# GAT and MoE kernel: the graph-phase software pipeline gets new lags on the Pool, scalar, vector and tensor engines and a new per-tick order on the scalar, vector and tensor engines, with one more stage

A Trainium2 kernel in raw Bass, reviewed for correctness before it was run.

## The reference

~~~python
import numpy as np
import jax
import jax.numpy as jnp
def _softmax(x, axis=-1):
    return jax.nn.softmax(x, axis=axis)
def _gelu(x):
    return jax.nn.gelu(x, approximate=True)
def _silu(x):
    return jax.nn.silu(x)
def _sigmoid(x):
    return jax.nn.sigmoid(x)
def _layernorm(x, axis=-1, eps=1e-05):
    m = jnp.mean(x, axis=axis, keepdims=True)
    v = jnp.var(x, axis=axis, keepdims=True)
    return (x - m) / jnp.sqrt(v + eps)
def _scatter_add(tgt, idx, src, axis=0):
    return tgt.at[idx].add(src)
def _segment_sum(src, seg, n):
    return jax.ops.segment_sum(src, seg, n)
kernel_name = 'mk_adj_ffn_d1_adj_r2_494dba'
def setup_inputs(seed: int=0):
    np.random.seed(seed)
    _w = jnp.asarray
    def _rec_inputs():
        import jax
        import jax.numpy as jnp
        _gk = jax.random.key(seed)
        x = -0.0002928 + 1 * jax.random.normal(jax.random.fold_in(_gk, 1), (32, 256, 256), jnp.float32)
        _a = jax.random.bernoulli(jax.random.fold_in(_gk, 2), 0.0625, (32, 256, 256))
        adj = _a.astype(jnp.int32)
        return (x, adj)
    x, adj = _rec_inputs()
    def _L0_gnn_setup():
        import jax, jax.numpy as jnp
        import numpy as np
        NEG_SLOPE = 0.2
        key = jax.random.key(seed)
        k1, k2, k3, k4, k5 = jax.random.split(key, 5)
        B, N, H = (8, 512, 256)
        node_features = jax.random.normal(k1, (B, N, H), dtype=jnp.float32)
        adjacency_matrix = jax.random.randint(k2, (B, N, N), 0, 2, dtype=jnp.int32)
        scale = 1.0 / np.sqrt(2 * H)
        attn_w_src = jax.random.uniform(k3, (H,), jnp.float32, -scale, scale)
        attn_w_dst = jax.random.uniform(k4, (H,), jnp.float32, -scale, scale)
        attn_b = jax.random.uniform(k5, (1,), jnp.float32, -scale, scale)
        return {'node_features': node_features, 'adjacency_matrix': adjacency_matrix, 'attn_w_src': attn_w_src, 'attn_w_dst': attn_w_dst, 'attn_b': attn_b}
    _L0_gnn_all = _L0_gnn_setup()
    _L0_gnn_in = {k: v for k, v in _L0_gnn_all.items() if k in ('attn_w_src', 'attn_w_dst', 'attn_b')}
    del _L0_gnn_all
    def _L0_ffn_setup():
        import jax, jax.numpy as jnp
        import numpy as np
        H = 256
        FF = 4 * H
        E = 8
        K = 2
        B, S = (4, 2048)
        key = jax.random.key(seed)
        ks = jax.random.split(key, 4)
        s = 0.02
        return {'x': jax.random.normal(ks[0], (B, S, H), dtype=jnp.float32), 'Wg': jax.random.normal(ks[1], (H, E), dtype=jnp.float32) * s, 'bg': jnp.zeros((E,), dtype=jnp.float32), 'W1': jax.random.normal(ks[2], (E, H, FF), dtype=jnp.float32) * s, 'b1': jnp.zeros((E, FF), dtype=jnp.float32), 'W2': jax.random.normal(ks[3], (E, FF, H), dtype=jnp.float32) * s, 'b2': jnp.zeros((E, H), dtype=jnp.float32)}
    _L0_ffn_all = _L0_ffn_setup()
    _L0_ffn_in = {k: v for k, v in _L0_ffn_all.items() if k in ('Wg', 'bg', 'W1', 'b1', 'W2', 'b2')}
    del _L0_ffn_all
    return {'x': x, 'adj': adj, 'L0_gnn_attn_w_src': _L0_gnn_in['attn_w_src'], 'L0_gnn_attn_w_dst': _L0_gnn_in['attn_w_dst'], 'L0_gnn_attn_b': _L0_gnn_in['attn_b'], 'L0_ffn_Wg': _L0_ffn_in['Wg'], 'L0_ffn_bg': _L0_ffn_in['bg'], 'L0_ffn_W1': _L0_ffn_in['W1'], 'L0_ffn_b1': _L0_ffn_in['b1'], 'L0_ffn_W2': _L0_ffn_in['W2'], 'L0_ffn_b2': _L0_ffn_in['b2']}
def reference(x, adj, L0_gnn_attn_w_src, L0_gnn_attn_w_dst, L0_gnn_attn_b, L0_ffn_Wg, L0_ffn_bg, L0_ffn_W1, L0_ffn_b1, L0_ffn_W2, L0_ffn_b2):
    import jax
    import jax.numpy as jnp
    def _L0_gnn_ref(node_features, adjacency_matrix, attn_w_src, attn_w_dst, attn_b):
        import jax, jax.numpy as jnp
        import numpy as np
        NEG_SLOPE = 0.2
        B, N, H = node_features.shape
        s_src = jnp.einsum('bnh,h->bn', node_features, attn_w_src)
        s_dst = jnp.einsum('bnh,h->bn', node_features, attn_w_dst)
        scores = s_src[:, :, None] + s_dst[:, None, :] + attn_b[0]
        scores = jax.nn.leaky_relu(scores, negative_slope=NEG_SLOPE)
        adj = adjacency_matrix.astype(jnp.float32) + jnp.eye(N, dtype=jnp.float32)[None]
        scores = jnp.where(adj == 0, -jnp.inf, scores)
        attn = jax.nn.softmax(scores, axis=-1)
        return jnp.einsum('bij,bjh->bih', attn, node_features)
    def _L0_ffn_ref(x, Wg, bg, W1, b1, W2, b2):
        import jax, jax.numpy as jnp
        import numpy as np
        H = 256
        FF = 4 * H
        E = 8
        K = 2
        B, S = (4, 2048)
        logits = x @ Wg + bg
        w, idx = jax.lax.top_k(logits, K)
        w = jax.nn.softmax(w, axis=-1)
        h = jax.nn.silu(jnp.einsum('bsh,ehf->ebsf', x, W1) + b1[:, None, None, :])
        y = jnp.einsum('ebsf,efh->ebsh', h, W2) + b2[:, None, None, :]
        comb = jnp.einsum('bske,bsk->ebs', jax.nn.one_hot(idx, E, dtype=x.dtype), w)
        return jnp.einsum('ebsh,ebs->bsh', y, comb)
    x = x + _L0_gnn_ref(_layernorm(x, axis=-1), adj, L0_gnn_attn_w_src, L0_gnn_attn_w_dst, L0_gnn_attn_b)
    x = x + _L0_ffn_ref(_layernorm(x, axis=-1), L0_ffn_Wg, L0_ffn_bg, L0_ffn_W1, L0_ffn_b1, L0_ffn_W2, L0_ffn_b2)
    return x
_drawn_inputs = setup_inputs
def setup_inputs(seed=0):
    import zlib
    import numpy as np
    out = dict(_drawn_inputs(seed))
    spreads = {'L0_ffn_bg': (0.0, 0.1), 'L0_ffn_b1': (0.0, 0.35), 'L0_ffn_b2': (0.0, 0.1)}
    factors = {}
    for name, (base, spread) in spreads.items():
        noise = np.random.default_rng([zlib.crc32(name.encode()), seed]).standard_normal(out[name].shape)
        drawn = base * np.exp(spread * noise) if base else spread * noise
        out[name] = jnp.asarray(drawn.astype(out[name].dtype))
    for name, factor in factors.items():
        out[name] = (out[name] * factor).astype(out[name].dtype)
    return out
~~~

## The kernel before

This version passed the check below.

Parts that the change does not touch are left out, as marked.

~~~python
from contextlib import ExitStack
import concourse.bass as bass
from concourse import mybir
F32 = mybir.dt.float32
F16 = mybir.dt.float16
BF16 = mybir.dt.bfloat16
I32 = mybir.dt.int32
ALU = mybir.AluOpType
ACT = mybir.ActivationFunctionType
AX = mybir.AxisListType
P = 128
GRAPHS = 32
N = 256
H = 256
E = 8
FF = 1024
RB = N // P
KT = H // P
FT = FF // P
TOKENS = GRAPHS * N
TRASH = P
TILE = 256
SUB = TILE // P
TILES = (2 * TOKENS) // TILE + E - 1
REGION = TOKENS + TILE
NULL_BASE = E * REGION
WORDS = H + 4
EPS = 1e-5
SLOPE = 0.2
BIG = 1e30
WSCALE = 256.0
U = 8
BATCH = 4
COLS = BATCH * RB
HALF = KT * FF
STAGES = 45
class At:
    def __init__(self, unit, m, o):
        self.unit, self.m, self.o = unit, m, o
        self.i = unit * m + o
    def back(self, n):
        return At(self.unit, self.m, self.o - n)
    def slot(self, n):
        return self.o % n
    def turn(self, n):
        return (self.unit // n) * self.m + self.o // n
    def within(self, n):
        return not isinstance(self.i, int) or 0 <= self.i < n
    def past(self, n):
        return not isinstance(self.i, int) or self.i >= n
def capped(value, n):
    return min(value, n) if isinstance(value, int) else value
def build_gat_moe(nc, x, adj, w_src, w_dst, attn_b, w_gate, b_gate, w1, b1, w2, b2, out):
    rows = nc.dram_tensor("expert_rows", [NULL_BASE + TILE, WORDS], F32, kind="Internal").ap()
    x_rows = x.rearrange("g (r p) h -> g p r h", p=P)
    adj_rows = adj.rearrange("g (r p) n -> g p r n", p=P)
    out_rows = out[0:TOKENS, :].rearrange("(g r p) h -> g p r h", r=RB, p=P)
    w1_rows = w1.rearrange("e (k p) f -> e p k f", p=P)
    w2_rows = w2.rearrange("e (t p) h -> e p t h", p=P)
    ctx = ExitStack()
    with ctx:
        def sb(name, shape, dt):
            return ctx.enter_context(nc.sbuf_tensor(name, shape, dt))[tuple(slice(0, n) for n in shape)]
        def sem(name):
            return ctx.enter_context(nc.semaphore(name))
        ctx.enter_context(nc.allow_non_contiguous_dma(reason="a few small vectors"))
        ctx.enter_context(nc.allow_low_precision(reason="places are whole numbers below 2^24"))
        W = sb("W", [P, E * 4 * HALF], F16)
        arena_at = [4 * 4 * HALF]
        def arena(words, dt=F32):
# ... lines 71 to 73 left out
            v = W[:, a:a + 2 * words]
            return v if dt == F16 else v.bitcast(dt)
        xb = [arena(RB * H).rearrange("p (r h) -> p r h", r=RB) for _ in range(8)]
        adjb = [arena(RB * N, I32).rearrange("p (r n) -> p r n", r=RB) for _ in range(4)]
# ... lines 78 to 168 left out
        bank = [ctx.enter_context(nc.psum_tensor(f"bank{i}", [P, 512], F32)) for i in range(4)]
        o_ps = ctx.enter_context(nc.psum_tensor("o_ps", [P, RB, 512], F32))
        bank += [None, None] + [ctx.enter_context(nc.psum_tensor(f"bank{i}", [P, 512], F32)) for i in (6, 7)]
# ... lines 172 to 204 left out
        ad_ready = sem("ad_ready")
        ad_copied = sem("ad_copied")
        diag_ready = sem("diag_ready")
        mask_ready = sem("mask_ready")
# ... lines 209 to 219 left out
        logits_ready = sem("logits_ready")
        logits_copied = sem("logits_copied")
        choose_steps = sem("choose_steps")
        prefix_ready = sem("prefix_ready")
# ... lines 224 to 247 left out
        CONSTS = 23
        CHOOSE = 13
        PLACE = 12
        PLAN = 18
        def ticks(eng, tick):
            for k in range(2 * U):
                tick(At(U, k // U, k % U))
            with eng.Fori(2, GRAPHS // U) as m:
                for k in range(U):
                    tick(At(U, m, k))
            for k in range(GRAPHS, STAGES):
                tick(At(U, k // U, k % U))
        SPLIT_STEPS = 2 * ((E - 2 + 1) // 2) + 1
        TURNS = (TILES - SPLIT_STEPS) // 2 - 1
# ... lines 262 to 274 left out
        def _(sp):
# ... lines 276 to 295 left out
            def load_w(q):
                if q >= 2:
                    sp.wait_ge(w_lo, q - 1)
                src = w1_rows if q % 2 == 0 else w2_rows
                sp.dma_start(stage[q % 2][:, :].rearrange("p (k f) -> p k f", k=KT if q % 2 == 0 else FT),
                             src[q // 2]).then_inc(w_in[q % 2], 16)
            load_x(At(U, 0, 0))
# ... lines 303 to 314 left out
            def tick(k):
                store_x2(k.back(9))
                if not (isinstance(k.i, int) and k.i == 1):
                    load_adj(k.back(1))
                if not (isinstance(k.i, int) and k.i == 0):
                    load_x(k)
                if isinstance(k.i, int) and k.i == U - 1:
                    load_w(0)
                    load_w(1)
                    sp.wait_ge(vconst_done, 1)
                    sp.dma_start(out[TOKENS:TOKENS + TRASH, :], template[:, 0, 0:H]).then_inc(trash_zeroed, 16)
                if isinstance(k.i, int) and k.i == GRAPHS + 2:
                    sp.wait_ge(const_steps, CONSTS)
                    sp.dma_start(rows[NULL_BASE:NULL_BASE + TILE, :].rearrange("(s p) w -> p s w", p=P),
# ... lines 329 to 340 left out
            def step(t):
                if t.within(TILES):
# ... lines 343 to 350 left out
                    sp.dma_start(xr[t.slot(2)][:, :, :],
                                 rows[bass.ds(base, TILE), :].rearrange("(s p) w -> p s w", p=P))\
                        .then_inc(xr_in[t.slot(2)], 16)
                if isinstance(t.i, int) and t.i < E - 2:
                    load_w(2 * (t.i + 2))
                    load_w(2 * (t.i + 2) + 1)
            steps(sp, step)
        @block.gpsimd
        def _(pool):
# ... lines 360 to 391 left out
            const(nc.gpsimd.iota(rowbuf[:, :, H:H + 1].bitcast(I32), pattern=[[P, 2 * COLS], [0, 1]],
                                 base=-2 * BATCH * N, channel_multiplier=1))
            pool.wait_ge(vconst_done, 1)
            const(nc.gpsimd.iota(template[:, 0, H:H + 1].bitcast(I32), pattern=[[0, 1]], base=TOKENS,
# ... lines 396 to 399 left out
            def root1(g):
                if g.within(GRAPHS):
# ... lines 402 to 411 left out
                    nc.gpsimd.tensor_tensor(rstd1[g.slot(2)][:, :], var1[:, :], minus_half[:, :], ALU.pow)\
                        .then_inc(root1_steps, 1)
            def root2(g):
                if g.within(GRAPHS):
                    pool.wait_ge(stats2_steps, 4 * (g.i + 1))
                    if g.past(1):
                        pool.wait_ge(root2_steps, 2 * g.i)
                    settle(pool, "pool")
                    nc.gpsimd.tensor_tensor(var2[:, :], mv2[g.slot(2)][:, :, 1], eps[:, :], ALU.add)\
                        .then_inc(root2_steps, 1)
                    pool.wait_ge(root2_steps, 2 * g.i + 1)
                    if g.past(2):
                        pool.wait_ge(xn_ready, 2 * (g.i - 1))
                    settle(pool, "pool")
                    nc.gpsimd.tensor_tensor(rstd2[g.slot(2)][:, :], var2[:, :], minus_half[:, :], ALU.pow)\
                        .then_inc(root2_steps, 1)
            def scatter(g):
                if g.within(GRAPHS):
                    pool.wait_ge(xn_ready, 2 * (g.i + 1))
                    pool.wait_ge(place_steps, PLACE * (g.turn(BATCH) + 1))
                    settle(pool, "pool")
                    for r in range(RB):
                        c = RB * g.slot(8) + r
                        for places in (slot_1, slot_2):
                            nc.gpsimd.indirect_dma_start(rows, bass.IndirectOffsetOnAxis(ap=places[:, c:c + 1], axis=0),
                                                         rowbuf[:, c, :], None).then_inc(scatter_done[g.slot(8)], 16)
            def free(g):
                if g.within(GRAPHS - 8):
                    pool.wait_ge(scatter_done[g.slot(8)], 64 * (g.turn(8) + 1))
                    pool.sem_inc(rows_free, 1)
            def tick(k):
                free(k.back(14))
                scatter(k.back(13))
                root1(k)
                root2(k.back(5))
            pool.sem_inc(rows_free, 8)
            ticks(pool, tick)
            for i, s in enumerate(x2_stored):
                pool.wait_ge(s, 16 * GRAPHS // 4)
            pool.wait_ge(trash_zeroed, 16)
            def step(t):
                v = t.back(2)
                if v.within(TILES):
                    pool.wait_ge(yout_ready, 2 * (v.i + 1))
                    pool.wait_ge(tok_copied, v.i + 1)
                    settle(pool, "pool")
                    for s in range(SUB):
                        nc.gpsimd.indirect_dma_start(
                            out, bass.IndirectOffsetOnAxis(ap=place_tok[v.slot(2)][:, s:s + 1], axis=0),
                            yout[v.slot(2)][:, s, :], None, compute_op=ALU.add).then_inc(added, 16)
                        pool.wait_ge(added, 16 * (SUB * v.i + s + 1))
                        settle(pool, "pool")
                if t.within(TILES):
                    pool.wait_ge(xr_in[t.slot(2)], 16 * (t.turn(2) + 1))
                    settle(pool, "pool")
                    nc.gpsimd.tensor_copy(place_tok[t.slot(2)][:, :], xr[t.slot(2)][:, :, H].bitcast(I32))\
                        .then_inc(tok_copied, 1)
            steps(pool, step)
        @block.scalar
        def _(sc):
            nc_act = nc.scalar.activation
            def exps(g):
                if g.within(GRAPHS):
                    sc.wait_ge(rowmax_steps, 5 * (g.i + 1))
                    if g.past(2):
                        sc.wait_ge(probs_turned, g.i - 1)
# ... lines 478 to 491 left out
            def copy_nfT(g):
                if g.within(GRAPHS):
# ... lines 494 to 496 left out
                    nc_act(nfT[g.slot(2)], nfT_ps, ACT.Copy).then_inc(nfT_copied, 1)
            def copy_probsT(g):
                if g.within(GRAPHS):
                    sc.wait_ge(probs_turned, g.i + 1)
                    if g.past(2):
                        sc.wait_ge(attn_ready, g.i - 1)
                    nc_act(probsT[g.slot(2)], probsT_ps, ACT.Copy).then_inc(probsT_ready, 1)
            def normalise2(g):
                if g.within(GRAPHS):
                    sc.wait_ge(shift2_ready, g.i + 1)
                    sc.wait_ge(rows_free, g.i + 1)
                    p = g.slot(2)
                    for r in range(RB):
                        nc_act(rowbuf[:, RB * g.slot(8) + r, 0:H], x2[g.slot(4)][:, r, :], ACT.Identity,
                               bias=shift2[p][:, r:r + 1], scale=rstd2[p][:, r:r + 1]).then_inc(xn_ready, 1)
            def copy_xnT(g):
                if g.within(GRAPHS):
                    sc.wait_ge(xnT_ready, g.i + 1)
                    if g.past(2):
                        sc.wait_ge(logits_ready, g.i - 1)
                    nc_act(xnT[g.slot(2)], xnT_ps, ACT.Copy).then_inc(xnT_copied, 1)
            def gate(b):
                sc.wait_ge(choose_steps, CHOOSE * (b + 1))
                nc_act(gate_e[:, :], gate_e[:, :], ACT.Exp).then_inc(gate_exp, 1)
            def split_hi(q):
                sc.wait_ge(w_in[q % 2], 16 * (q // 2 + 1))
                if q // 2 >= 4:
                    sc.wait_ge(plan_steps, PLAN)
                    for s in x2_stored:
                        sc.wait_ge(s, 16 * GRAPHS // 4)
                a = w_at(q // 2, 2 * (q % 2))
                nc_act(W[:, a:a + HALF], stage[q % 2][:, :], ACT.Copy, scale=WSCALE).then_inc(w_hi, 1)
            def tick(k):
                exps(k.back(3))
                normalise2(k.back(6))
                normalise(k.back(1))
                b = k.back(12)
                if k.o % BATCH == 0 and b.within(GRAPHS):
                    gate(b.turn(BATCH))
                copy_probsT(k.back(4))
                copy_nfT(k.back(1))
                copy_xnT(k.back(6))
            sc.wait_ge(const_steps, 3)
            nc_act(gate_e[:, 0:1], ones[:, 0:1], ACT.Exp).then_inc(passed["act"], 1)
            sc.wait_ge(passed["act"], 1)
            ticks(sc, tick)
            for q in range(4):
                split_hi(q)
            def x_hi(t):
                if t.within(TILES):
                    sc.wait_ge(xT_ready, t.i + 1)
                    if t.past(2):
                        sc.wait_ge(hidden_ready, 4 * (t.i - 1))
                    nc_act(xTh[t.slot(2)][:, :, :], xT_ps, ACT.Copy).then_inc(xT_hi, 1)
            def silu(t):
                if t.within(TILES):
                    e = sc.value_load(tile_expert[0:1, bass.ds(t.i, 1)], min_val=0, max_val=E - 1)
                    for j in range(4):
                        sc.wait_ge(hidden_ready, 4 * t.i + j + 1)
                        if j > 1 or t.past(1):
                            sc.wait_ge(parts_steps, 2 * (4 * t.i + j - 1))
                        settle(sc, "act")
                        for f in range(2):
                            ins = nc_act(act[j % 2][:, f, :], h_ps[j][:, f, :], ACT.Silu,
                                         bias=b1T[:, bass.ds(e * FT + 2 * j + f, 1)], scale=1.0 / WSCALE)
                        ins.then_inc(silu_ready, 1)
            def weigh(t):
                if t.within(TILES):
                    sc.wait_ge(ysum_ready, t.i + 1)
                    sc.wait_ge(weight_steps, 2 * (t.i + 1))
                    if t.past(2):
                        sc.wait_ge(added, 32 * (t.i - 1))
                    for s in range(SUB):
# ... lines 570 to 575 left out
            def step(t):
                weigh(t.back(2))
                silu(t)
                x_hi(t.back(-1))
                if isinstance(t.i, int) and t.i < E - 2:
                    split_hi(2 * (t.i + 2))
                    split_hi(2 * (t.i + 2) + 1)
            steps(sc, step)
        @block.vector
        def _(dve):
# ... lines 586 to 595 left out
            def stats1(g):
                if g.within(GRAPHS):
                    dve.wait_ge(x_in[g.slot(8)], 16 * (g.turn(8) + 1))
                    if g.past(1):
                        dve.wait_ge(stats1_steps, 4 * g.i)
# ... lines 601 to 607 left out
                    for r in range(RB):
                        v.bn_aggr(mv1[g.slot(2)][:, r, :], stat1[:, r, :]).then_inc(stats1_steps, 1)
            def stats2(g):
                if g.within(GRAPHS):
                    dve.wait_ge(x2_steps, 3 * (g.i + 1))
# ... lines 613 to 621 left out
                    for r in range(RB):
                        v.bn_aggr(mv2[g.slot(2)][:, r, :], stat2[:, r, :]).then_inc(stats2_steps, 1)
            def shifts1(g):
                if g.within(GRAPHS):
                    dve.wait_ge(root1_steps, 2 * (g.i + 1))
# ... lines 627 to 629 left out
                    v.scalar_tensor_tensor(out=shift1[p][:, :], in0=mv1[p][:, :, 0], scalar=-1.0, in1=rstd1[p][:, :],
                                           op0=ALU.mult, op1=ALU.mult).then_inc(shift1_ready, 1)
            def shifts2(g):
                if g.within(GRAPHS):
                    dve.wait_ge(root2_steps, 2 * (g.i + 1))
# ... lines 635 to 639 left out
            def mask(g):
                if g.within(GRAPHS):
                    dve.wait_ge(adj_in[g.slot(4)], 16 * (g.turn(4) + 1))
                    if g.past(2):
                        dve.wait_ge(scores_ready, g.i - 1)
                    v.tensor_tensor(noedge[g.slot(2)], adjb[g.slot(4)], minus_eye[:, :, :], ALU.is_equal)\
                        .then_inc(mask_ready, 1)
            def copy_ad(g):
                if g.within(GRAPHS):
                    dve.wait_ge(ad_ready, g.i + 1)
                    v.tensor_tensor(ad[g.slot(2)][:, :, :], ad_ps, ad_bias[:, :, :], ALU.add).then_inc(ad_copied, 1)
            def spread(g):
                if g.within(GRAPHS):
                    dve.wait_ge(ad_copied, g.i + 1)
                    if g.past(2):
                        dve.wait_ge(scores_ready, g.i - 1)
# ... lines 656 to 658 left out
            def row_max(g):
                if g.within(GRAPHS):
                    a = ad[g.slot(2)][:, :, 0]
                    done = 5 * g.i
                    dve.wait_ge(ad_copied, g.i + 1)
                    dve.wait_ge(scores_ready, g.i + 1)
                    v.tensor_reduce(rmax[:, :], s_ps, AX.X, ALU.max).then_inc(rowmax_steps, 1)
# ... lines 666 to 680 left out
            def join(g):
                if g.within(GRAPHS):
                    dve.wait_ge(exp_ready, 4 * (g.i + 1))
                    p = g.slot(2)
                    v.tensor_tensor(e1[p], e1[p], e2[p], ALU.max).then_inc(probs_ready, 1)
            def residual(g):
                if g.within(GRAPHS):
                    dve.wait_ge(attn_ready, g.i + 1)
# ... lines 689 to 693 left out
                    if g.past(4):
                        dve.wait_ge(x2_stored[g.slot(4)], 16 * g.turn(4))
                        dve.wait_ge(xn_ready, 2 * (g.i - 3))
                    for r in range(RB):
                        v.scalar_tensor_tensor(out=x2[g.slot(4)][:, r, :], in0=o_ps[:, r, 0:H], scalar=rinv[:, r:r + 1],
                                               in1=xb[g.slot(8)][:, r, :], op0=ALU.mult, op1=ALU.add)\
                            .then_inc(x2_steps, 1)
            def copy_logits(g):
                if g.within(GRAPHS):
                    dve.wait_ge(logits_ready, g.i + 1)
                    c = RB * g.slot(BATCH)
                    v.tensor_tensor(lg[:, c:c + RB, :], lg_ps, bg_sb[:, :, :], ALU.add).then_inc(logits_copied, 1)
            def over_experts(a):
                return a.unsqueeze(2).to_broadcast((P, COLS, E))
            def choose(b):
                flat = lambda t: t[:, :, :].rearrange("p c e -> p (c e)")
                done = CHOOSE * b
                dve.wait_ge(logits_copied, BATCH * (b + 1))
                v.tensor_reduce(top1[:, :], lg[:, :, :], AX.X, ALU.max).then_inc(choose_steps, 1)
                yield
# ... lines 714 to 751 left out
            def place(b, half):
# ... lines 753 to 755 left out
                    dve.wait_ge(place_steps, done + n)
                dve.wait_ge(prefix_ready, b + 1)
                dve.wait_ge(choose_steps, CHOOSE * (b + 1))
                v.tensor_tensor(slot_f[:, :, :], pre_ps, free_at[:, :].unsqueeze(1).to_broadcast((P, COLS, E)),
                                ALU.add).then_inc(place_steps, 1)
                dve.wait_ge(gate_exp, b + 1)
                v.tensor_scalar(gate_w1[:, :], gate_e[:, :], 1.0, None, ALU.add).then_inc(place_steps, 1)
                after(1)
                v.tensor_tensor(slot_s[0][:, :, :], slot_f[:, :, :], first[:, :, :], ALU.mult)\
                    .then_inc(place_steps, 1)
                v.tensor_tensor(slot_s[1][:, :, :], slot_f[:, :, :], second[:, :, :], ALU.mult)\
                    .then_inc(place_steps, 1)
                after(2)
                v.reciprocal(gate_w1[:, :], gate_w1[:, :]).then_inc(place_steps, 1)
                after(4)
                v.tensor_reduce(slot_1[:, mine], slot_s[0][:, :, :], AX.X, ALU.add).then_inc(place_steps, 1)
                v.tensor_reduce(slot_2[:, mine], slot_s[1][:, :, :], AX.X, ALU.add).then_inc(place_steps, 1)
                after(5)
                v.tensor_tensor(rowbuf[:, mine, H + 1], gate_e[:, :], gate_w1[:, :], ALU.mult)\
                    .then_inc(place_steps, 1)
                v.tensor_tensor(free_at[:, :], tot_ps, free_at[:, :], ALU.add).then_inc(place_steps, 1)
                v.tensor_copy(rowbuf[:, mine, H + 3], rank1[:, :]).then_inc(place_steps, 1)
                v.tensor_scalar(rowbuf[:, mine, H].bitcast(I32), rowbuf[:, mine, H].bitcast(I32),
                                2 * BATCH * N, None, ALU.add).then_inc(place_steps, 1)
                after(8)
                v.tensor_tensor(rowbuf[:, mine, H + 2], gate_w1[:, :], rowbuf[:, mine, H + 1], ALU.subtract)\
                    .then_inc(place_steps, 1)
                after(PLACE)
            def go_on(steps):
                next(steps, None)
            def tick(k):
                b = k.back(11)
                choice = choose(b.turn(BATCH)) if k.o % BATCH == 3 and b.within(GRAPHS) else iter(())
                peak, first_norm = row_max(k.back(3)), stats1(k)
                second_norm, sum_up_x2 = stats2(k.back(5)), residual(k.back(5))
                copy_logits(k.back(8))
                go_on(peak)
                go_on(choice)
                go_on(first_norm)
                go_on(choice)
                go_on(peak)
                shifts2(k.back(6))
                shifts1(k.back(1))
                go_on(peak)
                go_on(choice)
                go_on(first_norm)
                go_on(peak)
                go_on(choice)
                copy_ad(k.back(2))
                go_on(sum_up_x2)
                go_on(choice)
                spread(k.back(2))
                go_on(choice)
                go_on(sum_up_x2)
                go_on(choice)
                mask(k.back(1))
                go_on(choice)
                go_on(second_norm)
                go_on(choice)
                join(k.back(3))
                go_on(choice)
                go_on(second_norm)
                for _ in choice:
                    pass
                b = k.back(12)
                if k.o % BATCH == 0 and b.within(GRAPHS):
                    place(b.turn(BATCH), (b.o // BATCH) % 2)
            ticks(dve, tick)
            n = [0]
            def link(ins):
                n[0] += 1
                ins.then_inc(plan_steps, 1)
                dve.wait_ge(plan_steps, n[0])
            def over_tiles(a, width):
                return a.unsqueeze(1).to_broadcast((P, TILES, width))
            link(v.tensor_copy(region_end[:, :], free_at[:, :]))
            link(v.tensor_tensor(tiles_f[:, :], free_at[:, :], coef[:, 0:E], ALU.subtract))
            link(v.tensor_scalar(cnt_i[:, :], tiles_f[:, :], float(TILE - 1), None, ALU.add))
            link(v.tensor_scalar(tiles_i[:, :], cnt_i[:, :], TILE.bit_length() - 1, None, ALU.logical_shift_right))
            link(v.tensor_scalar(tiles_f[:, :], tiles_i[:, :], 1.0, None, ALU.max))
            link(v.tensor_tensor_scan(tile_end[:, :], ones[:, 0:E], tiles_f[:, :], 0.0, ALU.mult, ALU.add))
            link(v.tensor_tensor(tiles_f[:, :], tile_end[:, :], tiles_f[:, :], ALU.subtract))
            link(v.scalar_tensor_tensor(out=coef[:, 0:E], in0=tiles_f[:, :], scalar=-float(TILE), in1=coef[:, 0:E],
                                        op0=ALU.mult, op1=ALU.add))
            link(v.memset(coef[:, E:E + 1], 1e6))
            link(v.tensor_tensor(past[:, :, 0:E], over_tiles(tile_end[:, :], E),
                                 tile_no[:, :].unsqueeze(2).to_broadcast((P, TILES, E)), ALU.is_le))
            link(v.tensor_reduce(tile_e[:, :], past[:, :, 0:E], AX.X, ALU.add))
            link(v.tensor_scalar(tile_rank[:, :], tile_e[:, :], -1.0, float(E), ALU.mult, ALU.add))
            link(v.tensor_scalar(tile_expert[:, :], tile_e[:, :], float(E - 1), None, ALU.min))
            link(v.tensor_tensor(past[:, :, :], over_tiles(expert_no[:, :], E + 1),
                                 tile_e[:, :].unsqueeze(2).to_broadcast((P, TILES, E + 1)), ALU.is_equal))
            link(v.tensor_tensor(past[:, :, :], past[:, :, :], over_tiles(coef[:, :], E + 1), ALU.mult))
            link(v.tensor_reduce(tile_b[:, :], past[:, :, :], AX.X, ALU.add))
            link(v.scalar_tensor_tensor(out=tile_b[:, :], in0=tile_no[:, :], scalar=float(TILE), in1=tile_b[:, :],
                                        op0=ALU.mult, op1=ALU.add))
            link(v.tensor_scalar(tile_base[:, :], tile_b[:, :], float(NULL_BASE), None, ALU.min))
# ... lines 853 to 886 left out
            def weights(t):
                if t.within(TILES):
                    r = xr[t.slot(2)]
                    dve.wait_ge(xr_in[t.slot(2)], 16 * (t.turn(2) + 1))
                    if t.past(1):
                        dve.wait_ge(weight_steps, 2 * t.i)
# ... lines 893 to 901 left out
            def step(t):
# ... lines 903 to 905 left out
                weights(t)
                if isinstance(t.i, int) and t.i < E - 2:
                    split_lo(2 * (t.i + 2))
                    split_lo(2 * (t.i + 2) + 1)
            steps(dve, step)
        @block.tensor
        def _(pe):
            mm, tp = nc.tensor.matmul, nc.tensor.transpose
            pe.wait_ge(const_steps, CONSTS)
            pe.wait_ge(vectors_in, 16 * 8)
            tp(b1T_ps, b1_rows[:, :], ident[0:E * FT, 0:E * FT]).then_inc(b1_turned, 1)
            def turn_nf(g):
                if g.within(GRAPHS):
                    pe.wait_ge(nf_ready, 2 * (g.i + 1))
                    if g.past(1):
                        pe.wait_ge(nfT_copied, g.i)
                    for r in range(RB):
                        for k in range(KT):
                            ins = tp(nfT_ps[:, k, r * P:(r + 1) * P], nf[g.slot(4)][:, r, k * P:(k + 1) * P],
                                     ident[:, :])
                    ins.then_inc(nfT_ready, 1)
            def attend(g):
                if g.within(GRAPHS):
                    pe.wait_ge(probsT_ready, g.i + 1)
                    if g.past(1):
                        pe.wait_ge(x2_steps, 3 * g.i)
                    for r in range(RB):
                        for j in range(RB):
                            ins = mm(o_ps[:, r, 0:H + 1], probsT[g.slot(2)][:, j, r * P:(r + 1) * P],
                                     nf[g.slot(4)][:, j, 0:H + 1], start=(j == 0), stop=(j == RB - 1))
                    ins.then_inc(attn_ready, 1)
            def node_scores(g):
                if g.within(GRAPHS):
                    pe.wait_ge(nfT_copied, g.i + 1)
                    if g.past(1):
                        pe.wait_ge(ad_copied, g.i)
                    if g.past(6):
                        pe.wait_ge(logits_copied, g.i - 5)
                    for r in range(RB):
                        for k in range(KT):
                            ins = mm(ad_ps[:, r, :], nfT[g.slot(2)][:, k, r * P:(r + 1) * P], w_sd[:, k, :],
                                     start=(k == 0), stop=(k == KT - 1))
                    ins.then_inc(ad_ready, 1)
            def edge_scores(g):
                if g.within(GRAPHS):
                    pe.wait_ge(diag_ready, g.i + 1)
                    pe.wait_ge(mask_ready, g.i + 1)
                    if g.past(1):
                        pe.wait_ge(exp_ready, 4 * g.i)
                    for j in range(RB):
                        mm(s_ps[:, :, j * P:(j + 1) * P], ones[:, :],
                           diag[g.slot(2)][:, j, :].unsqueeze(1).to_broadcast((P, RB, P)), start=(j == 0), stop=False)
                    mm(s_ps, minus_big[:, :], noedge[g.slot(2)], start=False, stop=True).then_inc(scores_ready, 1)
            def turn_probs(g):
                if g.within(GRAPHS):
                    pe.wait_ge(probs_ready, g.i + 1)
                    if g.past(1):
                        pe.wait_ge(probsT_ready, g.i)
                    for r in range(RB):
                        for j in range(RB):
                            ins = tp(probsT_ps[:, j, r * P:(r + 1) * P], e1[g.slot(2)][:, r, j * P:(j + 1) * P],
                                     ident[:, :])
                    ins.then_inc(probs_turned, 1)
            def turn_xn(g):
                if g.within(GRAPHS):
                    pe.wait_ge(xn_ready, 2 * (g.i + 1))
                    if g.past(1):
                        pe.wait_ge(xnT_copied, g.i)
                    for r in range(RB):
                        for k in range(KT):
                            ins = tp(xnT_ps[:, k, r * P:(r + 1) * P],
                                     rowbuf[:, RB * g.slot(8) + r, k * P:(k + 1) * P], ident[:, :])
                    ins.then_inc(xnT_ready, 1)
            def gate_logits(g):
                if g.within(GRAPHS):
                    pe.wait_ge(xnT_copied, g.i + 1)
                    pe.wait_ge(ad_copied, capped(g.i + 6, GRAPHS))
                    if g.past(1):
                        pe.wait_ge(logits_copied, g.i)
                    for r in range(RB):
                        for k in range(KT):
                            ins = mm(lg_ps[:, r, :], xnT[g.slot(2)][:, k, r * P:(r + 1) * P], wg_sb[:, k, :],
                                     start=(k == 0), stop=(k == KT - 1))
                    ins.then_inc(logits_ready, 1)
            def count(b):
                pe.wait_ge(choose_steps, CHOOSE * (b + 1))
                mm(pre_ps, before[:, :], sel[:, :, :], start=True, stop=False)
                for c in range(COLS - 1):
                    mm(pre_ps[:, c + 1:COLS, :], ones_bf[:, :],
                       sel[:, c:c + 1, :].to_broadcast((P, COLS - 1 - c, E)), start=False, stop=(c == COLS - 2))
                for c in range(COLS):
                    ins = mm(tot_ps, ones_bf[:, :], sel[:, c, :], start=(c == 0), stop=(c == COLS - 1))
                ins.then_inc(prefix_ready, 1)
            def tick(k):
                attend(k.back(5))
                node_scores(k.back(2))
                turn_probs(k.back(4))
                turn_nf(k.back(1))
                edge_scores(k.back(2))
                turn_xn(k.back(6))
                b = k.back(12)
                if k.o % BATCH == 0 and b.within(GRAPHS):
                    count(b.turn(BATCH))
                gate_logits(k.back(7))
            ticks(pe, tick)
            def turn_x(t):
                if t.within(TILES):
                    pe.wait_ge(xr_in[t.slot(2)], 16 * (t.turn(2) + 1))
                    if t.past(1):
                        pe.wait_ge(xT_lo, t.i)
                    for s in range(SUB):
                        for k in range(KT):
                            ins = tp(xT_ps[:, k, s * P:(s + 1) * P], xr[t.slot(2)][:, s, k * P:(k + 1) * P],
                                     ident[:, :])
                    ins.then_inc(xT_ready, 1)
            def hidden(t):
                if t.within(TILES):
                    e = pe.value_load(tile_expert[0:1, bass.ds(t.i, 1)], min_val=0, max_val=E - 1)
                    pe.wait_ge(xT_lo, t.i + 1)
                    if isinstance(t.i, int) and t.i < E:
                        pe.wait_ge(w_lo, 2 * (t.i + 1))
                    for j in range(4):
                        if t.past(1):
                            pe.wait_ge(silu_ready, 4 * (t.i - 1) + j + 1)
                        settle(pe, "pe")
                        for f in (2 * j, 2 * j + 1):
                            n = 0
                            for k in range(KT):
                                for part, xT in ((0, xTh), (0, xTl), (1, xTh)):
                                    at = (part * HALF + k * FF + f * P)
                                    ins = mm(h_ps[j][:, f % 2, :], W[:, bass.ds(e * (4 * HALF) + at, P)],
                                             xT[t.slot(2)][:, k, :], start=(n == 0), stop=(n == 5))
                                    n += 1
                        ins.then_inc(hidden_ready, 1)
            def result(t):
# ... lines 1041 to 1062 left out
_INS = ["x", "adj", "L0_gnn_attn_w_src", "L0_gnn_attn_w_dst", "L0_gnn_attn_b", "L0_ffn_Wg", "L0_ffn_bg",
        "L0_ffn_W1", "L0_ffn_b1", "L0_ffn_W2", "L0_ffn_b2"]
def kernel(**inputs):
# ... lines 1066 to 1071 left out
    for name in _INS:
        a = _np.ascontiguousarray(inputs[name])
        arrays[f"in_{name}_dram"] = a
        args.append(nc.dram_tensor(f"in_{name}_dram", a.shape, _mybir.dt.from_np(a.dtype), kind="ExternalInput").ap())
    out = nc.dram_tensor("out_0_dram", (TOKENS + TRASH, H), F32, kind="ExternalOutput").ap()
# ... lines 1077 to 1080 left out
~~~

## The change

The graph phase runs as a skewed pipeline in which tick `k` handles a different graph at each step. The change moves the residual, second norm, gate logits, choice and scatter steps later by one or two ticks and raises `STAGES` to 46. Inside each tick it reorders ScalarE, VectorE and TensorE so that work whose inputs come from the previous tick goes first and the links of dependent chains are spaced by independent work. The waits that guard the score and logit PSUM areas are shifted to match the new lags.

~~~diff
--- before.py
+++ after.py
@@ -32,9 +32,9 @@
 U = 8
 BATCH = 4
 COLS = BATCH * RB
 HALF = KT * FF
-STAGES = 45
+STAGES = 46
 class At:
     def __init__(self, unit, m, o):
         self.unit, self.m, self.o = unit, m, o
         self.i = unit * m + o
@@ -439,12 +439,12 @@
                 if g.within(GRAPHS - 8):
                     pool.wait_ge(scatter_done[g.slot(8)], 64 * (g.turn(8) + 1))
                     pool.sem_inc(rows_free, 1)
             def tick(k):
-                free(k.back(14))
-                scatter(k.back(13))
+                free(k.back(15))
+                scatter(k.back(14))
                 root1(k)
-                root2(k.back(5))
+                root2(k.back(6))
             pool.sem_inc(rows_free, 8)
             ticks(pool, tick)
             for i, s in enumerate(x2_stored):
                 pool.wait_ge(s, 16 * GRAPHS // 4)
@@ -527,16 +527,16 @@
                 a = w_at(q // 2, 2 * (q % 2))
                 nc_act(W[:, a:a + HALF], stage[q % 2][:, :], ACT.Copy, scale=WSCALE).then_inc(w_hi, 1)
             def tick(k):
                 exps(k.back(3))
-                normalise2(k.back(6))
+                b = k.back(13)
+                if k.o % BATCH == 1 and b.within(GRAPHS):
+                    gate(b.turn(BATCH))
+                copy_xnT(k.back(8))
+                copy_probsT(k.back(4))
                 normalise(k.back(1))
-                b = k.back(12)
-                if k.o % BATCH == 0 and b.within(GRAPHS):
-                    gate(b.turn(BATCH))
-                copy_probsT(k.back(4))
+                normalise2(k.back(7))
                 copy_nfT(k.back(1))
-                copy_xnT(k.back(6))
             sc.wait_ge(const_steps, 3)
             nc_act(gate_e[:, 0:1], ones[:, 0:1], ACT.Exp).then_inc(passed["act"], 1)
             sc.wait_ge(passed["act"], 1)
             ticks(sc, tick)
@@ -783,43 +783,40 @@
                 after(PLACE)
             def go_on(steps):
                 next(steps, None)
             def tick(k):
-                b = k.back(11)
-                choice = choose(b.turn(BATCH)) if k.o % BATCH == 3 and b.within(GRAPHS) else iter(())
+                b = k.back(12)
+                choice = choose(b.turn(BATCH)) if k.o % BATCH == 0 and b.within(GRAPHS) else iter(())
                 peak, first_norm = row_max(k.back(3)), stats1(k)
-                second_norm, sum_up_x2 = stats2(k.back(5)), residual(k.back(5))
-                copy_logits(k.back(8))
+                second_norm, sum_up_x2 = stats2(k.back(6)), residual(k.back(6))
+                go_on(sum_up_x2)
+                shifts1(k.back(1))
                 go_on(peak)
+                go_on(sum_up_x2)
+                go_on(peak)
+                copy_ad(k.back(2))
+                go_on(peak)
+                shifts2(k.back(7))
+                copy_logits(k.back(9))
+                go_on(peak)
+                go_on(choice)
+                spread(k.back(2))
                 go_on(choice)
                 go_on(first_norm)
                 go_on(choice)
-                go_on(peak)
-                shifts2(k.back(6))
-                shifts1(k.back(1))
-                go_on(peak)
+                go_on(second_norm)
                 go_on(choice)
                 go_on(first_norm)
-                go_on(peak)
                 go_on(choice)
-                copy_ad(k.back(2))
-                go_on(sum_up_x2)
-                go_on(choice)
-                spread(k.back(2))
-                go_on(choice)
-                go_on(sum_up_x2)
+                go_on(second_norm)
                 go_on(choice)
                 mask(k.back(1))
                 go_on(choice)
-                go_on(second_norm)
-                go_on(choice)
                 join(k.back(3))
-                go_on(choice)
-                go_on(second_norm)
                 for _ in choice:
                     pass
-                b = k.back(12)
-                if k.o % BATCH == 0 and b.within(GRAPHS):
+                b = k.back(13)
+                if k.o % BATCH == 1 and b.within(GRAPHS):
                     place(b.turn(BATCH), (b.o // BATCH) % 2)
             ticks(dve, tick)
             n = [0]
             def link(ins):
@@ -938,10 +935,10 @@
                 if g.within(GRAPHS):
                     pe.wait_ge(nfT_copied, g.i + 1)
                     if g.past(1):
                         pe.wait_ge(ad_copied, g.i)
-                    if g.past(6):
-                        pe.wait_ge(logits_copied, g.i - 5)
+                    if g.past(8):
+                        pe.wait_ge(logits_copied, g.i - 7)
                     for r in range(RB):
                         for k in range(KT):
                             ins = mm(ad_ps[:, r, :], nfT[g.slot(2)][:, k, r * P:(r + 1) * P], w_sd[:, k, :],
                                      start=(k == 0), stop=(k == KT - 1))
@@ -978,9 +975,9 @@
                     ins.then_inc(xnT_ready, 1)
             def gate_logits(g):
                 if g.within(GRAPHS):
                     pe.wait_ge(xnT_copied, g.i + 1)
-                    pe.wait_ge(ad_copied, capped(g.i + 6, GRAPHS))
+                    pe.wait_ge(ad_copied, capped(g.i + 8, GRAPHS))
                     if g.past(1):
                         pe.wait_ge(logits_copied, g.i)
                     for r in range(RB):
                         for k in range(KT):
@@ -996,18 +993,18 @@
                 for c in range(COLS):
                     ins = mm(tot_ps, ones_bf[:, :], sel[:, c, :], start=(c == 0), stop=(c == COLS - 1))
                 ins.then_inc(prefix_ready, 1)
             def tick(k):
-                attend(k.back(5))
                 node_scores(k.back(2))
                 turn_probs(k.back(4))
+                turn_xn(k.back(8))
+                attend(k.back(5))
                 turn_nf(k.back(1))
+                gate_logits(k.back(9))
                 edge_scores(k.back(2))
-                turn_xn(k.back(6))
-                b = k.back(12)
-                if k.o % BATCH == 0 and b.within(GRAPHS):
+                b = k.back(13)
+                if k.o % BATCH == 1 and b.within(GRAPHS):
                     count(b.turn(BATCH))
-                gate_logits(k.back(7))
             ticks(pe, tick)
             def turn_x(t):
                 if t.within(TILES):
                     pe.wait_ge(xr_in[t.slot(2)], 16 * (t.turn(2) + 1))
~~~

## The check

The check is the build for the chip, then a run in the instruction-level simulator with its race detector on. The run must end, and the outputs must be finite and agree with the reference within bounds. The ways it can end:

A. it passes
B. a data race: two accesses to the same memory (SBUF, PSUM or DRAM) that nothing orders, a PSUM bank conflict among them
C. a semaphore race: a wait that different increments can meet, or an increment or clear that is not ordered with a wait and can change what the wait sees
D. deadlock or hang: instructions wait on each other for ever, whether the build finds the cycle, the simulator stops, or the run times out
E. NaN or inf turns up in an output or on the way
F. wrong values: finite, but they differ from the reference by more than the check allows
G. a read of memory that was never written or still holds another tile's data, or an access out of bounds
H. the build refuses the kernel: no space, an operand or instruction that the hardware rules do not allow, or a check of the builder such as low-precision accumulation
I. the chip stops the program with an error

## The review, before the run

**Lags and counts.** These close.
- `scatter(k.back(14))` reaches graph 31 at k=45, which `STAGES = 46` covers.
- `choose` runs at k=12, 16, ..., 40. `copy_logits(k.back(9))` handles graph 3 at k=12, ahead of the first `go_on(choice)`.
- `gate`, `count` and `place` run at k=13, ..., 41. With `b.o = k.o - 13`, `turn(BATCH)` and `half` stay right for negative offsets (k=17 gives batch 1, half 1).
- Every `past(n)` that is forced true inside the `Fori` holds, because the smallest graph there is 16 minus the lag.

**Rings.**
- `x2` (4 slots): `residual(k-6)` waits for `x2_stored` and `xn_ready` of graph k-10, at SP tick k-1 and ACT tick k-3. Safe.
- `xb` (8 slots): the last read of a graph is now at lag 6, before the reload at lag 8. The reload's wait is not shown and does not change.
- `rowbuf`, `slot_1`, `slot_2`: `normalise2` waits on `rows_free`. `place` inherits that order through `xn_ready`, `xnT_copied`, `logits_ready` and `choose_steps`. Safe.
- `ad` (2 slots): `row_max(k-3)` waits `scores_ready`, which implies `exps(k-4)`, before `copy_ad(k-2)` overwrites that slot. Safe.
- `mv2`, `rstd2`, `xnT`: relative lags are unchanged or wider, and the counted waits remain.

**PSUM area for scores and logits.** `gate_logits(k-9)` waits `ad_copied` ≥ k-1. `node_scores(k-2)` waits `logits_copied` ≥ k-9, meaning graph k-10. The two alternate with a copy between them, and the tail is capped at 32. No conflict is visible.

**Same-tick dependencies across engines.** Previously `gate_logits` had lag 7 and `copy_logits` lag 8, so VectorE waited for work of the tensor engine's previous tick. Both now have lag 9, so the handover is inside one tick. Program order on three queues then matters:
- VectorE: peak 1, peak 2, `copy_ad(k-2)`, peak 3, `shifts2`, `copy_logits(k.back(9))`, then the fourth `go_on(peak)`.
- TensorE: `node_scores`, `turn_probs`, `turn_xn`, `attend`, `turn_nf(k.back(1))`, then `gate_logits(k.back(9))`.
- ScalarE: `exps(k.back(3))` first, and `normalise(k.back(1))` after it.

At k=9, the first tick in which graph 0 has logits, the waits are:
- `copy_logits(0)` waits `logits_ready` ≥ 1, so it needs `gate_logits(0)`.
- `gate_logits(0)` stands behind `turn_nf(8)`, which waits `nf_ready` ≥ 18. Only 16 exist until `normalise(8)` runs.
- `normalise(8)` stands behind `exps(6)`, which begins with `sc.wait_ge(rowmax_steps, 5 * (g.i + 1))`, that is 35.
- `row_max(6)` gives its last increments in the fourth `go_on(peak)`, which stands behind `copy_logits(0)`.

That is a closed cycle. Ticks 0 to 8 escape it because `copy_logits` of a negative graph emits nothing.

The one premise not on the page is that the fourth section of `row_max` holds an instruction. It has five increments. The natural chain is maximum, add source score, leaky step, two biases: four dependent levels, which matches four `go_on(peak)` calls in both versions. The two-section generators likewise have exactly two calls each. With one, one, one and two increments per section, `rowmax_steps` stops at 33. Only an empty fourth section would break the cycle.

Other same-tick links are acyclic. `attend(k-5)` needs `residual(k-6)`, which needs `attend` of the previous tick. `normalise(k-1)` needs `shifts1`, which is early on VectorE. `edge_scores(k-2)` needs `spread` and `exps`, but no earlier step of that tick needs it.

**Numerics, shapes, rules.** No operand, dtype or formula changes, so wrong values, NaN or a build refusal have little ground. The Trainium skill's page on debugging hangs names unsatisfiable semaphore waits as a first cause of a kernel hang, and this has that shape.

Least trust: `copy_logits(k.back(9))` placed ahead of the last `go_on(peak)`, while `gate_logits` of the same tick follows `turn_nf`.

A 6%, B 3%, C 1%, D 86%, E 1%, F 1%, G 1%, H 1%, I 0%

Forecast: D

## The result

The version deadlocked.

~~~text
DeadlockException: Deadlock detected!
simulate(): machine quiescent with 6 timeline(s) still parked — deadlock:
  core 0 I-137: parked on SemWait { wait: SyncWait { sync_type: semaphore, id: 150, ant_name: Some("x2_steps"), wait_mode: sem_ge_imm, wait_value: Some(15), wait_reg: None }, receive_overhead_ns: 0 }
  core 0 I-2100: parked on SemWait { wait: SyncWait { sync_type: semaphore, id: 144, ant_name: Some("rowmax_steps"), wait_mode: sem_ge_imm, wait_value: Some(35), wait_reg: None }, receive_overhead_ns: 4 }
  core 0 I-3999: parked on SemWait { wait: SyncWait { sync_type: semaphore, id: 154, ant_name: Some("logits_ready"), wait_mode: sem_ge_imm, wait_value: Some(1), wait_reg: None }, receive_overhead_ns: 7 }
  core 0 I-4001: parked on DeviceAcquire { device: Engine { engine: DVE, component: WAIT_STAGE }, role: OTHER, parts: DeviceParts { mask: 65535, mode: 0 } }
  core 0 I-6468: parked on SemWait { wait: SyncWait { sync_type: semaphore, id: 136, ant_name: Some("nf_ready"), wait_mode: sem_ge_imm, wait_value: Some(18), wait_reg: None }, receive_overhead_ns: 12 }
  core 0 I-914: parked on SemWait { wait: SyncWait { sync_type: semaphore, id: 130, ant_name: Some("stats1_steps"), wait_mode: sem_ge_imm, wait_value: Some(40), wait_reg: None }, receive_overhead_ns: 8 }
  Core 0: DVE waits for PE, PE waits for ACT, ACT waits for DVE.
  The program has branches, so an instruction said to be still to come may never run.
  Core 0: DVE is stuck at I-3999 (TensorTensor, kernel.py:705): logits_ready (Sem154) is 0 and must be >= 1. PE I-6478 (Matmult, kernel.py:984) would add 1, but comes 9 instructions after I-6468, where PE is stuck; 23 more instructions would add to it.
  Core 0: PE is stuck at I-6468 (EventSemaphore, just before kernel.py:921): nf_ready (Sem136) is 16 and must be >= 18. ACT I-2112 (Activation, kernel.py:490) would add 1, but comes 9 instructions after I-2100, where ACT is stuck; 31 more instructions would add to it.
  Core 0: ACT is stuck at I-2100 (EventSemaphore, just before kernel.py:479): rowmax_steps (Sem144) is 33 and must be >= 35. DVE I-4002 (TensorTensor, kernel.py:677) would add 1, but comes 2 instructions after I-3999, where DVE is stuck; 86 more instructions would add to it.
  Core 0: PL is stuck at I-914 (EventSemaphore, just before kernel.py:406): stats1_steps (Sem130) is 36 and must be >= 40. DVE I-4009 (BNStats, kernel.py:602) would add 1, but comes 7 instructions after I-3999, where DVE is stuck; 59 more instructions would add to it.
[cut]
~~~

## The repair

A later version passed the same check. Against the failing version:

~~~diff
--- before.py
+++ after.py
@@ -790,20 +790,20 @@
                 second_norm, sum_up_x2 = stats2(k.back(6)), residual(k.back(6))
                 go_on(sum_up_x2)
                 shifts1(k.back(1))
                 go_on(peak)
                 go_on(sum_up_x2)
                 go_on(peak)
                 copy_ad(k.back(2))
                 go_on(peak)
                 shifts2(k.back(7))
+                go_on(peak)
                 copy_logits(k.back(9))
-                go_on(peak)
                 go_on(choice)
                 spread(k.back(2))
                 go_on(choice)
                 go_on(first_norm)
                 go_on(choice)
                 go_on(second_norm)
                 go_on(choice)
                 go_on(first_norm)
                 go_on(choice)
@@ -991,21 +991,21 @@
                     mm(pre_ps[:, c + 1:COLS, :], ones_bf[:, :],
                        sel[:, c:c + 1, :].to_broadcast((P, COLS - 1 - c, E)), start=False, stop=(c == COLS - 2))
                 for c in range(COLS):
                     ins = mm(tot_ps, ones_bf[:, :], sel[:, c, :], start=(c == 0), stop=(c == COLS - 1))
                 ins.then_inc(prefix_ready, 1)
             def tick(k):
                 node_scores(k.back(2))
                 turn_probs(k.back(4))
                 turn_xn(k.back(8))
+                gate_logits(k.back(9))
                 attend(k.back(5))
                 turn_nf(k.back(1))
-                gate_logits(k.back(9))
                 edge_scores(k.back(2))
                 b = k.back(13)
                 if k.o % BATCH == 1 and b.within(GRAPHS):
                     count(b.turn(BATCH))
             ticks(pe, tick)
             def turn_x(t):
                 if t.within(TILES):
                     pe.wait_ge(xr_in[t.slot(2)], 16 * (t.turn(2) + 1))
                     if t.past(1):
~~~

## Which parts matter

Each of these was run through the same check:

- only the part of the repair at lines 799 to 800 (from `copy_logits(k.back(9))`) of the failing version: passed the check
- only the part of the repair at lines 1000 to 1002 (from `attend(k.back(5))`) of the failing version: passed the check

## Why

**The fault.** `gate_logits` moved from lag 7 to lag 9 and `copy_logits` from lag 8 to lag 9. The logits handover from TensorE to VectorE, formerly from one tick to the next, now falls inside one tick. The order inside the ticks of three queues does not allow that; the three pairs of steps that form the ring stood in the same order before the change, and the new lags made that order matter.

The first such tick is k=9, where `k.back(9)` is graph 0. Each queue holds these steps, in code order:

- **VectorE:** three `go_on(peak)` calls for graph 6, then `copy_logits(k.back(9))` for graph 0, then the fourth `go_on(peak)`.
- **TensorE:** `turn_nf(k.back(1))` for graph 8, then `gate_logits(k.back(9))` for graph 0.
- **ScalarE:** `exps(k.back(3))` for graph 6, then `normalise(k.back(1))` for graph 8.

The waits close a ring:

- `copy_logits` waits `logits_ready` ≥ 1, which `gate_logits` would raise. TensorE has not reached it.
- `turn_nf` for graph 8 waits `nf_ready` ≥ 2·9 = 18. The message shows 16. The missing two come from the normalisation of graph 8, and ScalarE has not reached it.
- `exps` for graph 6 waits `rowmax_steps` ≥ 5·7 = 35. The message shows 33: six whole graphs give 30, and the three sections already run give 3. The last two come from the fourth `go_on(peak)`, behind the parked `copy_logits`.

The tool says the same: "DVE waits for PE, PE waits for ACT, ACT waits for DVE." In ticks 0 to 8 `copy_logits` has a negative graph and emits nothing, so the ring does not exist yet.

**Others parked.**

- Pool waits `stats1_steps` ≥ 40, which is `root1` for graph 9. Those steps come from `stats1`, later on the stuck VectorE queue.
- The wait for `x2_steps` ≥ 15 needs the residual of graph 4, which VectorE issues in tick 10.
- I-4001 waits for VectorE's wait stage.

None of these holds up the ring.

**The old version.** It also had `copy_logits` ahead of every `go_on(peak)`. It survived because `gate_logits` for that graph sat in TensorE's previous tick, so TensorE reached it without anything from VectorE's current tick.

**The repair.** It has two independent parts, and the run of each part alone passed. Either one cures the fault by cutting an edge of the ring; no wait is weakened.

- The fourth `go_on(peak)` now comes before `copy_logits`. VectorE brings `rowmax_steps` to 35 before it can park on the logits. `exps`, `normalise`, `turn_nf` and `gate_logits` then follow in turn.
- `gate_logits` now comes before `attend` and `turn_nf`. For graph 0 it waits `xnT_copied` ≥ 1, met by `copy_xnT` of ScalarE's tick 8. It also waits `ad_copied` ≥ 8, met by `copy_ad(k.back(2))` for graph 7, which stands ahead of `copy_logits` on VectorE. Nothing on that path needs `exps` of graph 6.

Having both is more than the check requires. In the second part the crossing of `turn_nf` is what matters by the code. `attend` for graph 4 needs `probsT_ready` ≥ 5, from ScalarE's tick 8, and `x2_steps` ≥ 12, from the residual of graph 3, whose two calls stand ahead of `copy_logits` in VectorE's tick 9. A version with `gate_logits` between `attend` and `turn_nf` was not run.

The changed counts in `capped(g.i + 8, GRAPHS)` and `logits_copied, g.i - 7`, the extra stage and the Pool lags stand unchanged in the repaired version and are no part of the ring.

**Not settled.** Nothing shown measures whether one half of the repair is faster than the other, or whether the new schedule is faster than the old.

## On a chip

By the code it would hang a chip too. The ring is made of the kernel's own semaphore waits on three queues that keep these steps in order (TensorE may load weights early, but its matmuls stay in program order), and the Trainium skill's architecture page says the engines have separate instruction streams synchronised only through semaphores; the page on debugging hangs lists unsatisfiable waits as a cause of a hang. No run on a chip is shown.

## The review in hindsight

The review was right, and it named the ring that the tool printed, with the same semaphores and the same numbers: `logits_ready` ≥ 1, `nf_ready` 16 against 18, `rowmax_steps` 33 against 35.

The deciding step was the observation "Both now have lag 9, so the handover is inside one tick", followed by writing out the program order of the three queues and working out the first tick in which graph 0 has logits. Lags and waits taken alone look consistent; only the position of each step inside the tick shows the ring.

It named one premise as not on the page, that the fourth section of `row_max` holds instructions, and inferred this from the five increments and the four `go_on(peak)` calls. The tool confirms it: the counter stands at 33, and the next increment belongs to a VectorE instruction after the parked one. A second premise was not printed either: the body of `normalise`, which the review took to raise `nf_ready`. The tool confirms that too, with the ScalarE instruction I-2112 that would add to `nf_ready` after the parked one. Calling the first the one premise not on the page was a small slip that did not touch the forecast.

## What to carry to other kernels

When a change of lags brings a producer and its consumer on another engine into the same tick, write out each queue's order for that tick and follow every wait in code order. A step that parks must not stand ahead of work that its producer's queue needs in order to reach the producer, directly or through a third engine. Work the first tick in which the late stage has real work, because earlier ticks emit nothing for it and hide the ring. Moving either end, the parked step later or the producer earlier, can break it, as both runs of the parts show here.
